# A change to a kernel

A Trainium2 kernel in raw Bass. Each change is traced through the code before it is run; then its result is given, and at the end why.

## The inputs

From the reference program:

~~~python
kernel_name = 'mk_seq_preln_d2_jaxref_r8_327f8a'
~~~

The reference program's inputs, by name, type and shape:

~~~text
L0_attn_h: float32 [4, 1024, 128]
L0_attn_W0: float32 [128, 384]
L0_attn_W1: float32 [128, 384]
L0_ffn_router_w: float32 [128, 8]
L0_ffn_router_b: float32 [8]
L0_ffn_W1: float32 [8, 128, 512]
L0_ffn_b1: float32 [8, 512]
L0_ffn_W2: float32 [8, 512, 128]
L0_ffn_b2: float32 [8, 128]
L1_attn_rms1_w: float32 [128]
L1_attn_rms2_w: float32 [128]
L1_attn_in_proj_w: float32 [512, 128]
L1_attn_conv_w: float32 [256, 4]
L1_attn_conv_b: float32 [256]
L1_attn_x_proj_w: float32 [40, 256]
L1_attn_dt_proj_w: float32 [256, 8]
L1_attn_dt_proj_b: float32 [256]
L1_attn_A_log: float32 [256, 16]
L1_attn_D_skip: float32 [256]
L1_attn_out_proj_w: float32 [128, 256]
L1_attn_fc1_w: float32 [256, 128]
L1_attn_fc1_b: float32 [256]
L1_attn_fc2_w: float32 [256, 256]
L1_attn_fc2_b: float32 [256]
L1_attn_fc3_w: float32 [128, 256]
L1_attn_fc3_b: float32 [128]
L1_ffn_wqkv: float32 [2, 128, 1536]
L1_ffn_q_scale: float32 [2, 64]
L1_ffn_k_scale: float32 [2, 64]
L1_ffn_wo: float32 [2, 512, 128]
L1_ffn_ln_g: float32 [2, 128]
L1_ffn_ln_b: float32 [2, 128]
L1_ffn_w1: float32 [2, 128, 682]
L1_ffn_b1: float32 [2, 682]
L1_ffn_w2: float32 [2, 341, 128]
L1_ffn_b2: float32 [2, 128]
~~~

## The kernel

This version passes the check below. Parts that the changes do not touch are left out, as marked.

~~~python
from collections import namedtuple
from contextlib import ExitStack
import numpy as np
import concourse.bass as bass
from concourse import mybir
F32 = mybir.dt.float32
BF16 = mybir.dt.bfloat16
U32 = mybir.dt.uint32
ACT = mybir.ActivationFunctionType
ALU = mybir.AluOpType
AX_X = mybir.AxisListType.X
P = 128
SEQS = 4
T = 1024
CH = 512
CHUNKS = T // CH
ALL = SEQS * T
# ... lines 18 to 20 left out
def done(t):
    return t + 1 + PRIME
def freed(t):
    return t - 1 + PRIME
def cols(t, width=CH):
    return bass.ds(t * width, width)
# ... lines 27 to 51 left out
def layer_norm(nc, mem, name, source, into, shifted=False, rms_into=None, loads=(), arriving=None):
# ... lines 53 to 58 left out
    with ExitStack() as ctx:
        def sb(what, shape):
            return ctx.enter_context(nc.sbuf_tensor(f"{name}_{what}", shape, F32))
# ... lines 62 to 66 left out
        bank = [ctx.enter_context(nc.psum_tensor(f"{name}_bank{n}", [P, CH], F32)) for n in range(8)]
        loaded, moved, centred, squared, variance, logged, rooted, through = semaphores(
            ctx, nc, name, "loaded moved centred squared variance logged rooted through")
        arrived = semaphores(ctx, nc, name, "arrived0 arrived1 arrived2 arrived3")
        block = ctx.enter_context(nc.Block())
        if loads:
            @block.sync
            def _(sp):
                if arriving is not None:
                    for t in range(ALL // CH):
                        if t >= AHEAD:
                            sp.wait_ge(arrived[t % AHEAD], 16 * (t // AHEAD))
                        sp.dma_start(source[:, cols(t)], arriving[:, cols(t)]).then_inc(arrived[t % AHEAD], 16)
# ... lines 80 to 86 left out
        def _(pe):
            for n in (centred, variance):
                pe.sem_inc(n, AHEAD)
            for b in range(0, ALL // (AHEAD * CH)):
                for m in range(AHEAD + 1):
                    if m < AHEAD:
# ... lines 93 to 98 left out
                        else:
                            of = source[:, cols(t)]
# ... lines 101 to 131 left out
        def _(dve):
# ... lines 133 to 136 left out
            for b in range(0, ALL // (AHEAD * CH)):
                if shifted:
                    for m in range(AHEAD):
                        t, k = b * AHEAD + m, m % CHUNKS
                        of_sequence = bass.ds(b * (AHEAD // CHUNKS) + m // CHUNKS, 1)
                        for rows, on in ((slice(0, 64), 0), (slice(64, 128), 1)):
                            last = nc.vector.tensor_copy(hs[rows, of_sequence, on + k * CH:on + (k + 1) * CH],
                                                         source[rows, cols(t)])
                        last.then_inc(moved, 1)
                for m in range(AHEAD):
                    t = b * AHEAD + m
                    dve.wait_ge(rooted, raised(t))
                    if kinds == 2:
                        nc.vector.tensor_tensor(rms_into[:, cols(t)], bank[m][:], rstd[:, m, 1], ALU.mult)
                    nc.vector.tensor_tensor(into[:, cols(t)], bank[m][:], rstd[:, m, 0], ALU.mult
# ... lines 152 to 156 left out
def return_and_norm(ctx, nc, mem, name, bank, source, into, rms_into):
    centre, mean, ident = mem["centre"], mem["mean"], mem["ident"]
    returned = mem["returned"]
    RING = 4
    CHUNKS_IN = ALL // CH
    square = mem["u"][:, 0, 0:ALL // 2].rearrange("p (n c) -> p n c", n=RING)
    log = mem["u"][:, 1].rearrange("p (n k c) -> p n k c", n=RING, k=2)
    rstd = mem["z"][:, 0].rearrange("p (n k c) -> p n k c", n=RING, k=2)
    back, added, centred, squared, variance, logged, rooted, through = semaphores(
        ctx, nc, name, "back added centred squared variance logged rooted through")
# ... lines 167 to 169 left out
    def tensor_program():
        for i in range(CHUNKS_IN + 2):
            t = lagging(i, 0)
            if t is not None:
                pe.wait_ge(returned[t], 16)
                if t >= RING:
                    pe.wait_ge(logged, t - RING + 1)
                to = bank[RING + t % RING][:].rearrange("q (p j) -> q j p", j=CH // P)
# ... lines 178 to 181 left out
            if t is not None:
                pe.wait_ge(added, t + 1)
                if t >= RING:
                    pe.wait_ge(through, t - RING + 1)
                nc.tensor.matmul(bank[t % RING][:], centre[:], source[:, cols(t)], start=True, stop=True
                                 ).then_inc(centred, 1)
            t = lagging(i, 2)
            if t is not None:
                pe.wait_ge(squared, t + 1)
                nc.tensor.matmul(bank[RING + t % RING][:], mean[:], square[:, t % RING], start=True, stop=True
                                 ).then_inc(variance, 1)
    def scalar_program():
        act.preload_act_table_set("natural_log_exp_and_others")
        for i in range(CHUNKS_IN + 1):
            t = lagging(i, 0)
            if t is not None:
                act.wait_ge(centred, t + 1)
                if t >= RING:
                    act.wait_ge(variance, t - RING + 1)
                nc.scalar.activation(square[:, t % RING], bank[t % RING][:], ACT.Square).then_inc(squared, 1)
            t = lagging(i, 1)
            if t is not None:
                act.wait_ge(variance, t + 1)
                nc.scalar.activation(log[:, t % RING, 0], bank[RING + t % RING][:], ACT.Ln, bias=EPS_LN)
                nc.scalar.activation(log[:, t % RING, 1], bank[RING + t % RING][:], ACT.Ln,
                                     scale=1.0 + EPS_RMS, bias=EPS_RMS * EPS_LN).then_inc(logged, 1)
                act.wait_ge(logged, t + 1)
                if t >= RING:
                    act.wait_ge(through, t - RING + 1)
                nc.scalar.activation(rstd[:, t % RING], log[:, t % RING], ACT.Exp, scale=-0.5).then_inc(rooted, 1)
    def vector_program():
        for i in range(CHUNKS_IN + 2):
            t = lagging(i, 0)
            if t is not None:
                dve.wait_ge(back, t + 1)
                nc.vector.tensor_tensor(source[:, cols(t)], source[:, cols(t)], bank[RING + t % RING][:], ALU.add
                                        ).then_inc(added, 1)
            t = lagging(i, 2)
            if t is not None:
                dve.wait_ge(rooted, t + 1)
                nc.vector.tensor_tensor(rms_into[:, cols(t)], bank[t % RING][:], rstd[:, t % RING, 1], ALU.mult)
                nc.vector.tensor_tensor(into[:, cols(t)], bank[t % RING][:], rstd[:, t % RING, 0], ALU.mult
# ... lines 224 to 227 left out
def min_gru(ctx, nc, mem, dram):
    x = mem["x"]
    LAYERS = ((0, 0), (1, 2))
    def sb(name, shape, dt=F32):
        return ctx.enter_context(nc.sbuf_tensor(f"gru_{name}", shape, dt))
# ... lines 233 to 237 left out
    cand, update, keep, gate, value, scan, mix = (
        of.rearrange("p (l k c) -> p l k c", l=2, k=2) for of in (
            mem["u"][:, 0, 0:ALL // 2], mem["u"][:, 0, ALL // 2:], mem["u"][:, 1, 0:ALL // 2], mem["u"][:, 1, ALL // 2:],
            mem["z"][:, 1, 0:ALL // 2], mem["z"][:, 1, ALL // 2:], mem["dt"][:, 1, ALL // 2:]))
    bank = [[ctx.enter_context(nc.psum_tensor(f"gru_bank{layer}{g}", [P, CH], F32)) for g in range(3)]
            for layer in range(2)]
    names = "gates cand update gate keep low fed value scan off gated h".split()
# ... lines 245 to 251 left out
    def tensor_program(behind):
        prime(pe, "gates")
        def step(b, k, live):
            for layer, lag in LAYERS:
                if live(lag):
# ... lines 257 to 259 left out
                    pe.wait_ge(s["fed"][layer], freed(t + 1))
                    pe.wait_ge(s["keep"][layer], freed(t + 1))
                    for g in range(3):
                        last = nc.tensor.matmul(bank[layer][g][:], w[:, layer, g], h[layer][:, cols(t)],
# ... lines 264 to 267 left out
    def scalar_program(between, behind):
        prime(act, "cand update gate keep")
        def step(b, k, live):
            for layer, lag in LAYERS:
                if live(lag):
                    t = b * 2 + k - lag
                    act.wait_ge(s["gates"][layer], done(t))
                    act.wait_ge(s["h"][layer], freed(t))
# ... lines 276 to 283 left out
    def gpsimd_program(between, behind):
        prime(pool, "off")
        pool.sem_inc(x_done, PRIME)
        def step(b, k, live):
            if live(3):
                t = b * 2 + k - 3
                pool.wait_ge(s["h"][1], done(t))
                nc.gpsimd.tensor_tensor(x[:, cols(t)], x[:, cols(t)], mix[:, 1, 1 - k], ALU.add
                                        ).then_inc(x_done, 1)
            between(b * 2 + k)
            for layer, lag in LAYERS:
                if live(lag):
                    t = b * 2 + k - lag
                    pool.wait_ge(s["scan"][layer], done(t))
                    if layer == 0:
                        pool.wait_ge(s["h"][0], freed(t))
                    else:
                        pool.wait_ge(x_done, freed(t))
                    nc.gpsimd.tensor_tensor(mix[:, layer, k], scan[:, layer, k], h[layer][:, cols(t)],
# ... lines 303 to 305 left out
    def vector_program(between, behind):
        prime(dve, "low fed value scan gated h")
        def step(b, k, live):
            scanned = [(layer, b * 2 + k - lag) for layer, lag in LAYERS if live(lag)]
            def feed(layer, t):
                dve.wait_ge(s["cand"][layer], done(t))
                nc.vector.tensor_scalar(cand[:, layer, k], cand[:, layer, k], 0.5, None, ALU.min
                                        ).then_inc(s["low"][layer], 1)
                dve.wait_ge(s["low"][layer], done(t))
# ... lines 315 to 319 left out
            for layer, t in mixed:
                dve.wait_ge(s["off"][layer], done(t))
                dve.wait_ge(s["keep"][layer], done(t))
                nc.vector.tensor_tensor(mix[:, layer, 1 - k], mix[:, layer, 1 - k], keep[:, layer, 1 - k],
                                        ALU.mult).then_inc(s["gated"][layer], 1)
            for layer, t in mixed:
                dve.wait_ge(s["gated"][layer], done(t))
                to = h[1][:, cols(t)] if layer == 0 else mix[:, 1, 1 - k]
                nc.vector.tensor_tensor(to, mix[:, layer, 1 - k], h[layer][:, cols(t)], ALU.add
# ... lines 329 to 332 left out
            for layer, t in scanned:
                dve.wait_ge(s["fed"][layer], done(t))
                dve.wait_ge(s["update"][layer], done(t))
                nc.vector.tensor_tensor(value[:, layer, k], value[:, layer, k], update[:, layer, k], ALU.mult
                                        ).then_inc(s["value"][layer], 1)
            for layer, t in scanned:
                dve.wait_ge(s["value"][layer], done(t))
                dve.wait_ge(s["gate"][layer], done(t))
                dve.wait_ge(s["off"][layer], freed(t))
                start = 0.0 if k == 0 else scan[:, layer, 0, CH - 1:CH]
                if k == 1:
                    dve.wait_ge(s["scan"][layer], freed(t + 1))
                nc.vector.tensor_tensor_scan(scan[:, layer, k], gate[:, layer, k], value[:, layer, k], start,
                                             ALU.mult, ALU.add).then_inc(s["scan"][layer], 1)
# ... lines 347 to 370 left out
def gru_and_experts(nc, mem, dram):
    with ExitStack() as ctx:
        def sb(name, shape):
            return ctx.enter_context(nc.sbuf_tensor(f"moe_{name}", shape, F32))
# ... lines 375 to 392 left out
def experts(ctx, nc, mem, dram, w, loads, gru):
    x, mean, ident, centre = mem["x"], mem["mean"], mem["ident"], mem["centre"]
    LAST_CHUNK = 2 * SEQS - 1
    def sb(name, shape, dt=F32):
        return ctx.enter_context(nc.sbuf_tensor(f"moe_{name}", shape, dt))
    w1, w2, b1, b2, router, router_b, order, before, ones, index, numbers, edge = (w[name] for name in (
        "w1", "w2", "b1", "b2", "router", "router_b", "order", "before", "ones", "index", "numbers", "edge"))
# ... lines 400 to 436 left out
    bank = [ctx.enter_context(nc.psum_tensor(f"moe_bank{n}", [P, CH], F32)) for n in range(2)]
# ... lines 438 to 467 left out
        for n, (to, of) in enumerate(loads):
# ... lines 469 to 498 left out
    def _(pe):
# ... lines 500 to 575 left out
        for b in range(0, PAIRS):
            for g in range(2):
                n = b * 2 + g
                pe.wait_ge(loaded[g], (b + 1) * 16 * GROUP)
                pe.wait_ge(s["columns"], freed(n))
# ... lines 581 to 583 left out
            for m in range(2 * GROUP + 1):
                if m < 2 * GROUP:
# ... lines 586 to 590 left out
                    pe.wait_ge(s["act"], freed(i))
# ... lines 592 to 596 left out
                if m >= 1:
                    i = b * 2 * GROUP + m - 1
                    g, j = divmod(m - 1, GROUP)
                    if j == 0:
                        pe.wait_ge(s["out"], freed(b * 2 + g))
# ... lines 602 to 615 left out
    def _(act):
        for name in "columns act".split():
            act.sem_inc(s[name], PRIME)
        def squared(p, k):
# ... lines 620 to 625 left out
            nc.scalar.activation(centred[:, t % 2], of[:], ACT.Copy).then_inc(s["squared"], 1)
# ... lines 627 to 638 left out
        def turned(p, k):
# ... lines 640 to 643 left out
            for j in range(PER):
                last = nc.scalar.activation(rows[:, t * PER + j, 0:P], bank[TURN[p]][:, j * P:(j + 1) * P], ACT.Copy,
# ... lines 646 to 681 left out
        for b in range(0, PAIRS):
            for g in range(2):
                act.wait_ge(s["columns_turned"], done(b * 2 + g))
                nc.scalar.activation(columns[:, g], bank[g][:], ACT.Copy).then_inc(s["columns"], 1)
            for m in range(2 * GROUP):
                i = b * 2 * GROUP + m
                act.wait_ge(s["up"], done(i))
                act.wait_ge(s["down"], freed(i))
# ... lines 690 to 737 left out
    def _(dve):
# ... lines 739 to 744 left out
        def ready():
            dve.wait_ge(small, 16 * SMALL)
            nc.vector.tensor_copy(empty[:, :, P], numbers[:, TOKEN_TILES:].broadcast_to([P, GROUP]))
            nc.vector.tensor_copy(rows[:, :, P], numbers[:, 0:TOKEN_TILES]).then_inc(s["cleared_tile"], 1)
            nc.vector.tensor_scalar(slots_before[:], index[:], float(P), None, ALU.mult)
            nc.vector.tensor_scalar(chosen[0][:, :, 0], edge[:, :, 0], 1.0 / P, None, ALU.mult
                                    ).then_inc(s["edges"], 1)
        def choose(p):
# ... lines 753 to 758 left out
            nc.vector.tensor_tensor(logits, of_logits(p), rstd[:, p % 2, 0:n].unsqueeze(2).broadcast_to([P, n, E]),
                                    ALU.mult).then_inc(s["scaled"], 1)
            dve.wait_ge(s["scaled"], p + 1)
            nc.vector.tensor_tensor(logits, logits, router_b[:].unsqueeze(1).broadcast_to([P, n, E]),
# ... lines 763 to 766 left out
            nc.vector.tensor_tensor(logits, logits, best.unsqueeze(2).broadcast_to([P, n, E]),
                                    ALU.is_equal).then_inc(s["same"], 1)
            dve.wait_ge(s["same"], p + 1)
            nc.vector.tensor_tensor(logits, logits, order[:].unsqueeze(1).broadcast_to([P, n, E]),
                                    ALU.mult).then_inc(s["preferred"], 1)
# ... lines 772 to 774 left out
            nc.vector.tensor_tensor(to[:, :, 1:].rearrange("p e j -> p j e"), logits,
                                    best.unsqueeze(2).broadcast_to([P, n, E]), ALU.is_equal
# ... lines 777 to 780 left out
            nc.vector.tensor_tensor_scan(earlier[p][:].rearrange("p e j -> p (e j)"),
                                         going[len(FRONTS[p])][:].rearrange("p e j -> p (e j)"),
                                         to[:].rearrange("p e j -> p (e j)"), 0.0,
                                         ALU.mult, ALU.add).then_inc(s["earlier"], 1)
# ... lines 785 to 787 left out
        def place(p):
# ... lines 789 to 791 left out
            nc.vector.tensor_tensor(placed, of_rank(p), chosen[p][:, :, 1:].rearrange("p e j -> p j e"), ALU.mult
# ... lines 793 to 813 left out
        nc.vector.tensor_tensor(further[:], filled_regions.unsqueeze(2)
                                .broadcast_to([1, E, TOKEN_TILES]), edge[0:1], ALU.is_gt).then_inc(s["fills"], 1)
# ... lines 816 to 818 left out
        nc.vector.tensor_tensor_scan(ends[:], ones[0:1, 0:E], blocks[:], 0.0, ALU.mult, ALU.add
                                     ).then_inc(s["ends"], 1)
        nc.vector.tensor_scalar(blocks[:], blocks[:], -float(P), float(REGION), ALU.mult, ALU.add
                                ).then_inc(s["shift"], 1)
        dve.wait_ge(s["ends"], 1)
        nc.vector.tensor_tensor(passed[:], index[0:1].unsqueeze(2).broadcast_to([1, BLOCKS, E]),
                                ends[:].unsqueeze(1).broadcast_to([1, BLOCKS, E]), ALU.is_ge
# ... lines 826 to 830 left out
        nc.vector.tensor_tensor(passed[:], passed[:], blocks[:].unsqueeze(1).broadcast_to([1, BLOCKS, E]),
                                ALU.mult).then_inc(s["shifted"], 1)
# ... lines 833 to 842 left out
        def pick(b, m):
            i = b * 2 * GROUP + m
            half = m % 4
            if m % GROUP == 0:
# ... lines 847 to 849 left out
                nc.vector.scalar_tensor_tensor(spare[:, g], slot_rows[:, g, :, P], float(ALL),
                                               slots_before[:, own], ALU.is_ge, ALU.mult
# ... lines 852 to 855 left out
            dve.wait_ge(s["up"], freed(i))
# ... lines 857 to 861 left out
        def result(b, g):
            dve.wait_ge(s["emptied"], freed(b * 2 + g))
# ... lines 864 to 878 left out
        dve.wait_ge(s["emptied"], freed(2 * PAIRS - 1))
        for of, first in ((5, 0), (4, GROUP // 2)):
# ... lines 881 to 886 left out
        nc.vector.tensor_scalar(in_w, in_w, mem["rms_w"][:, 0:1], None, ALU.mult)
        returning.vector_program()
SSM = ("zeroed decay_ready u_in uz raw tap z conv0 conv1 "
       "conv u dbc low hi rest1 mid rest2 parts dtraw size small dtlog dt")
SCAN = ("dtu c da0 da1 dbu state0 state1 carried seen seen_apart y gated out branch "
        "weights fc3 fc1_folded squared power logged rstd normed up hidden0 half hidden1 down x "
        "centred spread_squared variance spread_logged rooted ready operands")
STATES = 16
CHUNK_STEPS = STATES
ALL_STEPS = 2 * SEQS * STATES
POST = STATES + 4
LAST_STEP = POST + (2 * SEQS - 1) * STATES + 16
# ... lines 899 to 902 left out
def up_to(n, each=1):
    return (n + 1) * each
def apart_through(i):
    return i // STATES * len(APART) + sum(n <= i % STATES for n in APART)
# ... lines 907 to 910 left out
MAMBA = (("dbc_w", "dbc_w", [P, 2, P], F32), ("out_w", "out_w", [P, 2, P], F32),
         ("rms_w", "rms1", [P, 1], F32), ("conv_w", "conv_w", [P, 2, 4], F32), ("conv_b", "conv_b", [P, 2], F32),
         ("skip", "skip", [P, 2], F32), ("a_log", "a_log", [P, 2, STATES], F32), ("dt_w", "dt_w", [P, 2 * P], F32),
         ("unit", "unit", [P, 1], F32))
def mamba_weights(ctx, nc):
    return {name: ctx.enter_context(nc.sbuf_tensor(f"ssm_{name}", shape, dt)) for name, _, shape, dt in MAMBA}
# ... lines 917 to 919 left out
def home(ctx, nc):
    return {name: ctx.enter_context(nc.sbuf_tensor(f"home_{name}", [P, 2, ALL], F32)) for name in ("dt", "u", "z")}
def mamba_and_attention(nc, mem, dram):
    ident, branch = mem["ident"], mem["branch"]
    x, mean, centre = mem["x"], mem["mean"], mem["centre"]
    RING = 4
    B_RING = 3
    C0, DA0, Y0, W0, W1 = 1, 2, 4, 6, 7
    with ExitStack() as ctx:
        ring = ExitStack()
        def kept(name, shape):
            return ctx.enter_context(nc.sbuf_tensor(f"ssm_{name}", shape, F32))
# ... lines 932 to 941 left out
        pick = sb("pick", [P, STATES, P], BF16)
        skip_w = sb("skip_w", [P, 2, P])
        decay = sb("decay", [P, 2, STATES])
        fc3 = dbc_w
        parts = sb("parts", [P, ALL], BF16)
        dtu = sb("dtu", [P, 2, 2, CH])
        b_all = sb("b_all", [P, B_RING, CH])
        c_all = sb("c_all", [P, 2, CH])
        dbu = sb("dbu", [P, RING, 2, CH])
        state = sb("state", [P, RING, 2, CH])
        seen = sb("seen", [P, 2, 2, CH])
        carry = sb("carry", [P, STATES, 2])
        shared = dbu[:].rearrange("p (a b) h c -> p a (b h c)", a=2)
        raw = [shared[:, :, k * 2 * CH:k * 2 * CH + 3 + CH] for k in range(CHUNKS)]
        conv = state
        low = c_all
        rest = dtu[:, 1]
        b_rows = nc.dram_tensor("ssm_b_rows", (2 * STATES, ALL), F32, kind="Internal").ap()
        size = seen
        pair = [ring.enter_context(nc.psum_tensor(f"ssm_bank{n}", [P, 2, CH], F32)) for n in range(4)]
        bank = [pair[n // 2][:, n % 2] for n in range(8)]
# ... lines 963 to 965 left out
        b_loaded = semaphores(ctx, nc, "scan", "b_loaded0 b_loaded1 b_loaded2")
# ... lines 967 to 970 left out
        def posted(i, at):
            t, phase = divmod(i - POST - at, STATES)
            return t if phase == 0 and 0 <= t < 2 * SEQS else None
        def real(i):
            return 0 <= i < ALL_STEPS
        def attended(i):
            g, phase = divmod(i - OPENS, EVERY)
            return g if phase == 0 and g >= 0 else None
        def attended_through(i):
            return (i - OPENS) // EVERY + 1
        @block.sync
        def _(sp):
            def load_b(i):
                t, n = divmod(i, STATES)
                if real(i - B_RING):
                    sp.wait_ge(r["dbu"], up_to(i - B_RING))
                    sp.wait_ge(b_loaded[i % B_RING], 16 * (i // B_RING))
                if n == 0:
                    sp.wait_ge(b_stored[t % 2], 16 * (2 + t // 2))
                sp.dma_start(b_all[:, i % B_RING], b_rows[n:n + 1, t * CH:(t + 1) * CH].partition_broadcast(P)
                             ).then_inc(b_loaded[i % B_RING], 16)
            for to, name in ((pick, "pick"), (fc1, "fc1"), (fc2, "fc2"), (rms2, "rms2"), (mlp_b, "mlp_b")):
                sp.dma_start(to[:], dram[name]).then_inc(r["weights"], 16)
            for t in range(2 * SEQS):
                sp.wait_ge(s["low"], done(t))
                sp.dma_start(b_rows[:, t * CH:(t + 1) * CH], low[0:2 * STATES, t % 2]).then_inc(b_stored[t % 2], 16)
# ... lines 997 to 1003 stand in the diff
            loads = attend_loads(mem, dram, 0) + attend_loads(mem, dram, 1)
            FROM = POST + (SEQS - 1) * STATES + 24
# ... lines 1006 to 1011 stand in the diff
                    load_b(i)
                if real(i - 2) and (i - 2) % STATES in APART:
                    t, n = divmod(i - 2, STATES)
                    a = apart_through(i - 2) - 1
                    if a >= 2:
                        sp.wait_ge(r["seen_apart"], a - 1)
                        sp.wait_ge(c_loaded[a % 2], 16 * (a // 2))
                    sp.dma_start(c_all[:, a % 2], b_rows[STATES + n:STATES + n + 1, t * CH:(t + 1) * CH]
                                 .partition_broadcast(P)).then_inc(c_loaded[a % 2], 16)
                if i == FROM:
                    sp.wait_ge(r["ready"], SEQS)
                if FROM <= i < FROM + len(loads):
                    to, of = loads[i - FROM]
                    sp.dma_start(to, of).then_inc(r["operands"], 16)
            for to, of in loads[ALL_STEPS + 2 - FROM:]:
                sp.dma_start(to, of).then_inc(r["operands"], 16)
            sp.wait_ge(r["operands"], OPERANDS)
            sp.wait_ge(r["weights"], 80)
            sp.wait_ge(r["fc3"], 16)
            for m, n in enumerate(b_loaded):
                sp.wait_ge(n, 16 * len(range(m, ALL_STEPS, B_RING)))
# ... lines 1033 to 1036 left out
        def _(pe):
            for name in "u_in uz dbc dtraw".split():
                pe.sem_inc(s[name], PRIME)
            for b in range(0, SEQS):
                for k in range(2):
                    t = b * 2 + k
                    pe.wait_ge(s["z"], freed(t))
                    for m, made in enumerate((None, "u_in", None, "uz")):
                        last = nc.tensor.matmul(bank[4 * k + m][:], in_w[:, m * P:(m + 1) * P], x0[:, cols(t)],
# ... lines 1046 to 1049 left out
            for b in range(0, SEQS):
                for k in range(2):
                    t = b * 2 + k
                    pe.wait_ge(s["u"], done(t))
                    pe.wait_ge(s["rest1"], freed(t))
                    for half in range(2):
                        last = nc.tensor.matmul(bank[k][:], dbc_w[:, half], u[:, half, cols(t)],
                                                start=half == 0, stop=half == 1)
                    last.then_inc(s["dbc"], 1)
                for k in range(2):
                    t = b * 2 + k
                    pe.wait_ge(s["low"], done(t))
                    pe.wait_ge(s["dt"], freed(t))
                    if t == 1:
                        pe.wait_ge(s["z"], done(2 * SEQS - 1))
                    for half in range(2):
                        last = nc.tensor.matmul(bank[2 + 2 * k + half][:], dt_w[:, half * P:(half + 1) * P],
                                                low[:, k], start=True, stop=True)
                    last.then_inc(s["dtraw"], 1)
            pe.wait_ge(s["parts"], done(2 * SEQS - 1))
            pe.wait_ge(r["weights"], 80)
            pe.wait_ge(s["dt"], done(2 * SEQS - 1))
            for i in range(LAST_STEP + 1):
                if real(i - 3) and (i - 3) % STATES not in APART:
                    t, n = divmod(i - 3, STATES)
                    if real(i - 4):
                        pe.wait_ge(r["seen"], here_through(i - 4))
                    nc.tensor.matmul(bank[C0][:], pick[:, n], chunk_of(parts, t), start=True, stop=True
                                     ).then_inc(r["c"], 1)
                if real(i - 4):
                    t, n = divmod(i - 4, STATES)
# ... lines 1081 to 1090 left out
                    for half in range(2):
                        last = nc.tensor.matmul(bank[Y0 + half][:], ident[:], seen[:, n % 2, half],
                                                start=n == 0, stop=n == STATES - 1)
# ... lines 1094 to 1143 left out
                                     ).then_inc(r["centred"], 1)
                t = posted(i, 15)
                if t is not None:
                    pe.wait_ge(r["spread_squared"], up_to(t))
                    nc.tensor.matmul(bank[W0][:], mean[:], chunk_of(dt[:, 0], t), start=True, stop=True
                                     ).then_inc(r["variance"], 1)
                if i == OPENS + BEHIND:
                    attend.tensor_start()
                if attended(i - BEHIND) is not None:
                    attend.tensor_step(attended(i - BEHIND))
            for g in range(attended_through(LAST_STEP - BEHIND), LAST + 1):
                attend.tensor_step(g)
        @block.scalar
        def _(act):
            for name in "raw tap z u low hi size small dtlog".split():
                act.sem_inc(s[name], PRIME)
            for n in b_stored:
                act.sem_inc(n, 16)
            act.wait_ge(s["zeroed"], 1)
            def reduced(b):
                for k in range(2):
# ... lines 1165 to 1173 stand in the diff
                    act.wait_ge(s["u_in"], done(t))
                    act.wait_ge(s["conv"], freed(t))
                    act.wait_ge(s["raw"], freed(t + 1))
                    if k == 1:
                        nc.scalar.activation(raw[1][:, :, 0:3], raw[0][:, :, CH:CH + 3], ACT.Copy)
                    for half in range(2):
                        last = nc.scalar.activation(raw[k][:, half, 3:3 + CH], bank[4 * k + half][:], ACT.Copy)
                    last.then_inc(s["raw"], 1)
                    act.wait_ge(s["u"], freed(t))
                    for half in range(2):
                        last = nc.scalar.activation(conv[:, k, half], bank[4 * k + half][:], ACT.Identity,
                                                    scale=conv_w[:, half, 3:4], bias=conv_b[:, half:half + 1])
                    last.then_inc(s["tap"], 1)
                    act.wait_ge(s["uz"], done(t))
                    for half in range(2):
                        last = nc.scalar.activation(z[:, half, cols(t)], bank[4 * k + 2 + half][:], ACT.Silu)
                    last.then_inc(s["z"], 1)
                else:
                    reduced(0)
                if live(1):
                    act.wait_ge(s["conv"], done(t - 1))
                    act.wait_ge(s["zeroed"], 1)
                    for half in range(2):
                        last = nc.scalar.activation(u[:, half, cols(t - 1)], conv[:, 1 - k, half], ACT.Silu)
# ... lines 1198 to 1200 left out
            for b in range(0, SEQS):
                if b >= 1:
                    reduced(b)
                for k in range(2):
                    t = b * 2 + k
                    act.wait_ge(s["dtraw"], done(t))
                    act.wait_ge(s["dt"], freed(t))
# ... lines 1208 to 1221 left out
            for i in range(LAST_STEP + 1):
                if real(i - 2):
                    t, n = divmod(i - 2, STATES)
# ... lines 1225 to 1229 left out
                if real(i - 3) and (i - 3) // STATES % 2 == 0:
                    t, n = divmod(i - 3, STATES)
                    act.wait_ge(r["state1"], up_to(i - 3))
                    nc.scalar.activation(carry[:, n], state[:, n % RING, :, CH - 1], ACT.Copy
                                         ).then_inc(r["carried"], 1)
                t = posted(i, 2)
                if t is not None:
# ... lines 1237 to 1239 left out
                    nc.scalar.activation(chunk_of(branch, t), bank[W0][:], ACT.Copy).then_inc(r["branch"], 1)
# ... lines 1241 to 1259 left out
                    nc.scalar.activation(chunk_of(x, t), bank[W0][:], ACT.Identity, bias=mlp_b[:, 4:5]
                                         ).then_inc(r["x"], 1)
                t = posted(i, 14)
                if t is not None:
                    act.wait_ge(r["centred"], up_to(t))
                    nc.scalar.activation(chunk_of(dt[:, 0], t), bank[W1][:], ACT.Square
                                         ).then_inc(r["spread_squared"], 1)
                t = posted(i, 16)
                if t is not None:
                    act.wait_ge(r["variance"], up_to(t))
                    log_and_root(t, W0, None, r["spread_logged"], r["rooted"])
                if attended(i - BEHIND) is not None:
                    attend.scalar_step(attended(i - BEHIND))
            for g in range(attended_through(LAST_STEP - BEHIND), LAST + 1):
                attend.scalar_step(g)
        @block.gpsimd
        def _(pool):
            def increments(t):
                pool.wait_ge(s["dt"], done(t))
                if t >= 2:
# ... lines 1280 to 1300 stand in the diff
                        pool.wait_ge(s["dt"], done(2 * SEQS - 1))
                    pool.wait_ge(r["state1"], up_to(j))
                    a = apart_through(j) - 1
                    pool.wait_ge(c_loaded[a % 2], 16 * (a // 2 + 1))
                    if real(j - 2):
                        pool.wait_ge(r["y"], up_to(j - 2))
                    nc.gpsimd.tensor_tensor(seen[:, j % 2], state[:, j % RING],
                                            c_all[:, a % 2:a % 2 + 1].broadcast_to([P, 2, CH]), ALU.mult
                                            ).then_inc(r["seen_apart"], 1)
                if attended(i - AHEAD) is not None:
                    attend.gpsimd_step(attended(i - AHEAD))
            for g in range(attended_through(LAST_STEP - AHEAD), LAST + 1):
                attend.gpsimd_step(g)
        @block.vector
        def _(dve):
            for name in "conv0 conv1 conv rest1 mid rest2 parts dt".split():
                dve.sem_inc(s[name], PRIME)
            nc.vector.memset(raw[0][:, :, 0:3], 0.0).then_inc(s["zeroed"], 1)
            for half in range(2):
                nc.vector.tensor_scalar(skip_w[:, half], ident[:], skip[:, half:half + 1], None, ALU.mult)
            nc.vector.tensor_scalar(decay[:], a_log[:], -1.0, None, ALU.mult).then_inc(s["decay_ready"], 1)
            for b in range(0, SEQS):
                for k in range(2):
                    t = b * 2 + k
                    dve.wait_ge(s["tap"], done(t))
                    for tap, finished in ((2, "conv0"), (1, "conv1"), (0, "conv")):
                        for half in range(2):
                            at = raw[k][:, half, tap:tap + CH]
                            last = nc.vector.scalar_tensor_tensor(conv[:, k, half], at,
                                                                  conv_w[:, half, tap:tap + 1],
                                                                  conv[:, k, half], ALU.mult, ALU.add)
# ... lines 1332 to 1335 left out
            nc.vector.tensor_scalar(fc1[:], fc1[:], rms2[:, 0:1], None, ALU.mult).then_inc(r["fc1_folded"], 1)
            for b in range(0, SEQS):
                for k in range(2):
                    t = b * 2 + k
                    dve.wait_ge(s["hi"], done(t))
                    nc.vector.tensor_tensor(rest[64:128, k], bank[k][64:128, :], parts[64:128, cols(t)], ALU.subtract
                                            ).then_inc(s["rest1"], 1)
                    dve.wait_ge(s["rest1"], done(t))
                    nc.vector.tensor_scalar(parts[64:128, cols(t)], rest[64:128, k], 1.0, None, ALU.mult).then_inc(s["mid"], 1)
                    dve.wait_ge(s["mid"], done(t))
                    nc.vector.tensor_tensor(rest[96:128, k], rest[96:128, k], parts[96:128, cols(t)], ALU.subtract
                                            ).then_inc(s["rest2"], 1)
                    dve.wait_ge(s["rest2"], done(t))
                    nc.vector.tensor_scalar(parts[96:128, cols(t)], rest[96:128, k], 1.0, None, ALU.mult).then_inc(s["parts"], 1)
                for k in range(2):
                    t = b * 2 + k
                    dve.wait_ge(s["dtlog"], done(t))
                    for half in range(2):
                        last = nc.vector.scalar_tensor_tensor(dt[:, half, cols(t)], bank[2 + 2 * k + half][:], 0.0,
                                                              size[:, k, half], ALU.max, ALU.add)
                    last.then_inc(s["dt"], 1)
            for i in range(LAST_STEP + 1):
                t = posted(i, -2)
                if t is not None:
                    dve.wait_ge(r["y"], up_to(t * STATES + STATES - 1))
                    for half in range(2):
                        at = chunk_of(z[:, half], t)
                        last = nc.vector.tensor_tensor(at, bank[Y0 + half][:], at, ALU.mult)
                    last.then_inc(r["gated"], 1)
                t = posted(i, 3)
                if t is not None:
                    dve.wait_ge(r["rstd"], up_to(t))
                    dve.wait_ge(r["branch"], up_to(t))
                    nc.vector.tensor_tensor(chunk_of(dt[:, 0], t), chunk_of(branch, t), bank[W1][:], ALU.mult
                                            ).then_inc(r["normed"], 1)
                t = posted(i, 15)
                if t is not None:
                    dve.wait_ge(r["rooted"], up_to(t))
                    nc.vector.tensor_tensor(chunk_of(branch, t), bank[W1][:], chunk_of(dt[:, 1], t), ALU.mult
                                            ).then_inc(r["ready"], 1)
                if real(i):
                    t, n = divmod(i, STATES)
                    dve.wait_ge(r["dbu"], up_to(i))
                    if t % 2 == 1:
                        dve.wait_ge(r["carried"], t // 2 * STATES + n + 1)
                    if real(i - RING):
                        if (i - RING) % STATES in APART:
                            dve.wait_ge(r["seen_apart"], apart_through(i - RING))
                        if (i - RING) // STATES % 2 == 0:
                            dve.wait_ge(r["carried"], (i - RING) // (2 * STATES) * STATES + (i - RING) % STATES + 1)
                    for half in range(2):
                        dve.wait_ge(r[f"da{half}"], up_to(i))
                        start = 0.0 if t % 2 == 0 else carry[:, n, half:half + 1]
                        nc.vector.tensor_tensor_scan(state[:, i % RING, half], bank[DA0 + half][:],
                                                     dbu[:, i % RING, half], start, ALU.mult, ALU.add
                                                     ).then_inc(r[f"state{half}"], 1)
                j = i - 1
                if real(j) and j % STATES not in APART:
                    dve.wait_ge(r["state1"], up_to(j))
# ... lines 1395 to 1397 left out
                    nc.vector.tensor_tensor(seen[:, j % 2], state[:, j % RING],
                                            bank[C0][:].unsqueeze(1).broadcast_to([P, 2, CH]),
                                            ALU.mult).then_inc(r["seen"], 1)
# ... lines 1401 to 1426 left out
def attend_operands(ctx, nc, mem):
    def sb(name, shape, dt=F32):
        return ctx.enter_context(nc.sbuf_tensor(f"ffn_{name}", shape, dt))
# ... lines 1430 to 1469 left out
        for to, of in ((0, 32), (32, 0)):
# ... lines 1471 to 1479 left out
def attention(ctx, nc, mem, dram, r):
    x, branch, ident, centre, mean = (mem[name] for name in ("x", "branch", "ident", "centre", "mean"))
    def sb(name, shape, dt=F32):
        return ctx.enter_context(nc.sbuf_tensor(f"at_{name}", shape, dt))
# ... lines 1484 to 1513 left out
    sp, pe, act, pool, dve = nc.sync, nc.tensor, nc.scalar, nc.gpsimd, nc.vector
    LAST_CHUNK_OF_ALL = ALL_CHUNKS - 1
    def real(n):
        return 0 <= n < ALL_TILES
# ... lines 1518 to 1628 left out
    def values(c, parts):
        for p in parts:
# ... lines 1631 to 1635 left out
    def down(c, parts):
        for p in parts:
# ... lines 1638 to 1641 left out
        if parts[-1] == PARTS_OF_HID - 1:
            last.then_inc(s["down"], 1)
    def tensor_step(g):
# ... lines 1645 to 1708 left out
        if real(n):
# ... lines 1710 to 1713 left out
            if n == 0:
                pe.wait_ge(s["masks"], 32)
                for parity in range(2):
                    nc.tensor.matmul(scores[:, parity].rearrange("p (h j) -> p h j", h=4), eye16[:],
                                     mask[:, 1:2].broadcast_to([P, 4, TILE]),
# ... lines 1719 to 1790 left out
    def scalar_step(g):
        n = g - OUT
        if real(n):
# ... lines 1794 to 1797 left out
            nc.scalar.activation(oT[:, :, :, at:at + TILE], one[:].rearrange("p (a m t) -> p a m t", a=2, m=2), ACT.Copy
                                 ).then_inc(s["oT_copied"], 1)
        n = g - SCORE
        if real(n):
# ... lines 1802 to 1804 left out
            nc.scalar.activation(qT[:, n % 2], two[:, 0].rearrange("p (m t) -> p m t", m=4), ACT.Copy
# ... lines 1806 to 1809 left out
            last = nc.scalar.activation(kT[:, :, at:at + TILE], turned, ACT.Copy)
            if n % PER_CHUNK == PER_CHUNK - 1:
                last = nc.scalar.activation(kT[:, :, 0:WINDOW], turned[:, :, WINDOW:TILE], ACT.Copy)
# ... lines 1813 to 1820 left out
        if real(n) and n >= 1:
# ... lines 1822 to 1825 left out
            nc.scalar.activation(scores[:].rearrange("p a (h j) -> p (a h) j", h=4),
                                 mask[:, opening:opening + 1].broadcast_to([P, HEADS, TILE]), ACT.Copy
# ... lines 1828 to 1841 left out
        if real(g):
# ... lines 1843 to 1847 left out
            nc.scalar.activation(qk[g % 2], two[:].rearrange("p a n -> p (a n)"), ACT.Copy
# ... lines 1849 to 1854 left out
            nc.scalar.activation(v[:, g % HELD], one[:], ACT.Copy).then_inc(s["v_copied"], 1)
# ... lines 1856 to 1864 left out
        if real(n):
# ... lines 1866 to 1870 left out
            nc.scalar.activation(pT[:].rearrange("p h j -> p (h j)"), two[:].rearrange("p a n -> p (a n)"),
                                 ACT.Copy).then_inc(s["pT_copied"], 1)
        if real(g):
            squares(g)
    def gpsimd_step(g):
# ... lines 1876 to 1882 left out
        if real(m):
            pool.wait_ge(s["inv"], up_to(m))
            nc.gpsimd.tensor_tensor(prob[m % 2], prob[m % 2],
                                    inv[:, m % 2].unsqueeze(2).broadcast_to([P, HEADS, TILE]), ALU.mult
                                    ).then_inc(s["weighted"], 1)
        if real(n):
            pool.wait_ge(s["added"], up_to(n))
            pool.wait_ge(s["rnorm"], up_to(n))
            nc.gpsimd.tensor_tensor(heads, heads,
                                    rnorm[:, n % 2].unsqueeze(2).broadcast_to([P, 2 * HEADS, HEAD]),
                                    ALU.mult).then_inc(s["scaled"], 1)
# ... lines 1894 to 1904 left out
    def tables(layer):
        for n in range(2):
            nc.vector.tensor_tensor(turn[layer][:, n], turn[layer][:, n],
                                    scales[:, layer, n].unsqueeze(1).broadcast_to([P, TILES, 2, HEAD]),
                                    ALU.mult).then_inc(s["tables"], 1)
    def fold():
# ... lines 1911 to 1916 left out
        for layer in range(LAYERS):
            last = nc.vector.tensor_scalar(w1[:, layer], w1[:, layer], ln_g[:, layer:layer + 1], None,
                                           ALU.mult)
        last.then_inc(s["folded"], 1)
    def prods(c, parts):
        for p in parts:
# ... lines 1923 to 1925 left out
            nc.vector.scalar_tensor_tensor(hidden[p][0:size], glu[VALUE_BANK[p]][0:size, :],
                                           b1[0:size, c // LAYER_CHUNKS, 0, p:p + 1], hidden[p][0:size],
                                           ALU.add, ALU.mult).then_inc(s["prod"], 1)
# ... lines 1929 to 1937 left out
    def vector_step(g):
        n = g - NORM
        if real(n):
# ... lines 1941 to 1953 left out
            for m in range(2):
                of = qk[n % 2][:, m * INNER:(m + 1) * INNER].rearrange("p (h d) -> p h d", d=HEAD)
                to = direct[:, n % TURNED, m * INNER:(m + 1) * INNER].rearrange("p (h d) -> p h d", d=HEAD)
                nc.vector.tensor_tensor(
                    to, of, table[:, 0, n % TILES, m:m + 1].broadcast_to([P, HEADS, HEAD]), ALU.mult)
            for half in range(2):
                h0, h1 = 32 * half, 32 * (1 - half)
                for m in range(2):
                    of = qk[n % 2][:, m * INNER:(m + 1) * INNER].rearrange("p (h d) -> p h d", d=HEAD)
                    to = crossed[n % 2][:, m * INNER:(m + 1) * INNER].rearrange("p (h d) -> p h d", d=HEAD)
                    last = nc.vector.tensor_tensor(
                        to[:, :, h0:h0 + 32], of[:, :, h1:h1 + 32],
                        table[:, 1, n % TILES, m:m + 1, h0:h0 + 32].broadcast_to([P, HEADS, 32]), ALU.mult)
# ... lines 1967 to 1996 left out
        if c is not None:
# ... lines 1998 to 2000 left out
            nc.vector.tensor_tensor(normed, glu[WO_BANK][:], rstd[:], ALU.mult).then_inc(s["normed"], 1)
# ... lines 2002 to 2004 left out
        if real(n):
# ... lines 2006 to 2013 left out
            nc.vector.tensor_tensor(prob[n % 2], of,
                                    peak[:, n % 2].unsqueeze(2).broadcast_to([P, HEADS, TILE]),
# ... lines 2016 to 2033 left out
def shape_constants():
# ... lines 2035 to 2039 left out
    pick = pick[:, STATES:]
# ... lines 2041 to 2124 left out
~~~

## The check

Each version is built for the chip and then run in the instruction-level simulator with its race detector on. The run must end, and the outputs must be finite and agree with the reference within bounds. A version can fail by a data race, a semaphore race, a deadlock, NaN or inf, wrong values, a read of memory that it has not written, or a refusal by the build. The simulator fills memory that was never written with NaN and refuses most reads of bytes that still belong to an earlier tile.

## Change 1, to the kernel above

~~~diff
--- before.py
+++ after.py
@@ -997,7 +997,7 @@
                 if t == 0:
                     for n in range(B_RING):
                         load_b(n)
-                if t == 2:
+                if t == 4:
                     load_b(B_RING)
             sp.wait_ge(s["dbc"], done(2 * SEQS - 1))
             sp.dma_start(fc3[:], dram["fc3"]).then_inc(r["fc3"], 16)
@@ -1006,6 +1006,7 @@
             for i in range(ALL_STEPS + 2):
                 if i == B_RING + 1:
                     sp.wait_ge(s["dtraw"], done(2 * SEQS - 1))
+                    sp.wait_ge(s["hi"], done(2 * SEQS - 1))
                     for m in b_stored:
                         sp.wait_ge(m, 16 * (1 + SEQS))
                 if real(i) and i > B_RING:
@@ -1165,9 +1166,9 @@
                     t = b * 2 + k
                     act.wait_ge(s["dbc"], done(t))
                     act.wait_ge(s["dtraw"], freed(t))
+                    act.wait_ge(s["hi"], freed(t))
                     act.wait_ge(b_stored[k], b * 16 + 16)
                     nc.scalar.activation(low[:, k], bank[k][:], ACT.Identity, bias=unit[:]).then_inc(s["low"], 1)
-                    nc.scalar.activation(parts[:, cols(t)], bank[k][:], ACT.Copy).then_inc(s["hi"], 1)
             def step(b, k, live):
                 t = b * 2 + k
                 if live(0):
@@ -1280,21 +1281,38 @@
                     pool.wait_ge(r["dbu"], up_to((t - 1) * STATES - 1))
                 nc.gpsimd.tensor_tensor(dtu[:, t % 2], dt[:, :, t * CH:(t + 1) * CH], u[:, :, t * CH:(t + 1) * CH],
                                         ALU.mult).then_inc(r["dtu"], 1)
+            def spread_high(t):
+                pool.wait_ge(s["low"], done(t))
+                nc.gpsimd.tensor_copy(parts[:, cols(t)], low[:, t % 2]).then_inc(s["hi"], 1)
+            for t in range(4):
+                spread_high(t)
             increments(0)
             pool.wait_ge(s["conv"], done(2 * SEQS - 1))
+            def increment(i):
+                t = i // STATES
+                if i % STATES == 0:
+                    pool.wait_ge(r["dtu"], up_to(t))
+                pool.wait_ge(b_loaded[i % B_RING], 16 * (i // B_RING + 1))
+                if real(i - RING):
+                    pool.wait_ge(r["state1"], up_to(i - RING))
+                nc.gpsimd.tensor_tensor(dbu[:, i % RING], dtu[:, t % 2],
+                                        b_all[:, i % B_RING:i % B_RING + 1, :].broadcast_to([P, 2, CH]), ALU.mult
+                                        ).then_inc(r["dbu"], 1)
+            increment(0)
+            increment(1)
+            spread_high(4)
+            spread_high(5)
+            increment(2)
+            spread_high(6)
+            spread_high(7)
+            increment(3)
             for i in range(LAST_STEP + 1):
                 if real(i):
                     t, n = divmod(i, STATES)
-                    if n == 0:
-                        pool.wait_ge(r["dtu"], up_to(t))
                     if n == STATES // 2 and t + 1 < 2 * SEQS:
                         increments(t + 1)
-                    pool.wait_ge(b_loaded[i % B_RING], 16 * (i // B_RING + 1))
-                    if real(i - RING):
-                        pool.wait_ge(r["state1"], up_to(i - RING))
-                    nc.gpsimd.tensor_tensor(dbu[:, i % RING], dtu[:, t % 2],
-                                            b_all[:, i % B_RING:i % B_RING + 1, :].broadcast_to([P, 2, CH]), ALU.mult
-                                            ).then_inc(r["dbu"], 1)
+                    if i >= RING:
+                        increment(i)
                 j = i - 2
                 if real(j) and j % STATES in APART:
                     if j == APART[0]:
~~~

### Trace

1. The diff, hunk by hunk.
   - SP store loop: `load_b(B_RING)`, that is `load_b(3)`, moves from t=2 to t=4. It touches `b_all[:, 0]`, `b_loaded[0]`, `r["dbu"]`.
   - SP scan loop: a wait on `s["hi"]` for `done(7)` is added at i=4. It guards `c_all`, of which `low` is an alias.
   - ACT `reduced`: a wait on `hi`, `freed(t)`, is added. The copy of `bank[k]` into `parts`, which raised `hi`, is removed.
   - Pool: `spread_high(t)` copies `low[:, t % 2]` (fp32, SBUF) into `parts` (bf16, SBUF) and raises `hi`. `increment(i)` holds the old dbu product. 0..3 are emitted before the loop, interleaved with `spread_high`; the loop starts at RING.

2. Operand legality. GpSimd may not touch PSUM, and the Trainium skill's PSUM page makes that absolute. The new copy reads `low`, which is `c_all`, an SBUF tensor [P, 2, CH] in F32, and writes `parts`, `sb("parts", [P, ALL], BF16)`. Both sides are [P, 512] and `tensor_copy` is an ordinary Pool operation with a cast. No PSUM operand appears. The bytes of `low` are written by ACT under `low`, and the copy waits `s["low"]`, `done(t)`.

3. Does the value stay the same? The old copy took `bank[k]` plainly; `low` is `Identity` with `bias=unit[:]`. So `parts` now carries bank + unit. On rows where `unit` is 0 the sum equals the bank. B and C rows already reach `b_rows` from `low[0:2 * STATES]`, so unit must be 0 there. The rows that `pick` selects include copies of C from which DVE forms residuals: `bank[k][64:128] - parts[64:128]`. If `unit` is nonzero on a row that `pick` reads, C is wrong; if on another row, the matmul multiplies a finite value by zero. The contents of `unit` and most of `pick` are left out. `unit` feeds the `dt_w` matmul, whose bias row is naturally not a C row. Rounding of the hi part is compensated by the residual, which DVE takes against the stored bf16. This remains a modest doubt about F.

4. The priming of `hi`. ACT still does `act.sem_inc(s["hi"], PRIME)` while Pool now makes the other increments. Can a wait be met by a wrong mix? Pool's first increment follows `low` `done(0)`, which ACT raises after all its primes on its queue. So the prime comes before any Pool increment. The values PRIME+1.. come only from Pool, in t order.

5. Reuse of `low`. Its readers for t are PE (dt matmul), the SP store and now Pool. ACT before t=2 waits `dtraw` `freed(2)` = 1+PRIME (t=0 done), `hi` 1+PRIME (t=0 copied), and `b_stored[0]` 32 (store 0 landed). For t=7: `hi` 6+PRIME, so t=5 is copied; `b_stored[1]` 64, that is stores 1, 3, 5 on the prime of 16. All three readers are covered.
   The later reuse as `c_all` by DMA follows SP's waits on dtraw(7), `hi` `done(7)` and both b_stored at 80, set at i=4. An earlier `c_all` load would need APART to hold 0 or 1, and that tuple is left out. This same guard position also protects the unchanged PE and store reads, so the new hi wait covers Pool wherever those are covered.

6. PSUM `bank[k]`. ACT reads it for low; DVE reads partitions 64 to 127 after `hi` `done(t)`. Because hi(t) follows low(t), ACT's read ends before DVE's begins, so ACT and DVE do not collide in the bank. PE writes dbc(t) after `rest1` `freed(t)`, that is rest1(t-2), after hi(t-2), after low(t-2). At the scan start PE waits `parts` `done(7)`, which carries low(7) too. The removed ACT read took no other ordering away in the printed lines.

7. `parts` itself. Pool writes all 128 partitions of column t, then DVE rewrites 64:128 and 96:128 after `hi`. PE reads after `parts` `done(7)`, itself after hi(7), which also covers rows 0 to 63. Pool writes each column only once, so no later `hi` copy reuses it.

8. Deadlock, first trips. Pool begins with `spread_high(0..3)`, needing low(0..3). low(2) needs dbc(2), which needs rest1(0), which needs hi(0): given. It needs dtraw(0), and ACT must pass dtlog(0), dtlog(1) of b=0, fed by PE's dtraw(0), (1) from low(0), (1). low(3) likewise. None waits for dbu. Then `increments(0)` needs dt(0), and DVE reaches it after hi(0), hi(1). conv(7) is earlier on DVE.

9. Middle trips. `increment(0)` needs dtu(0) and `b_loaded[0]` at 16; SP issues loads 0..2 after store 0, each waiting at most `b_stored[0]` ≥ 32, which store 0 gives. `increment(1)` needs `b_loaded[1]` 16. SP at t=4 issues store 4, then `load_b(3)` waits `dbu` ≥ 1 and `b_loaded[0]` ≥ 16. low(4) needs hi(2), dbc(4), store 2: none depends on dbu. dbu(0) depends only on low 0..3. So SP passes. Had the load stayed at t=2, store 3 would only have waited for low(3)-dependent work: low(3) needs store 1, but low(5) needs store 3, and dbu(0) needs only low(3). The move is thus harmless either way.

10. Last trips. hi(4), hi(5) need low(4), low(5); low(5) needs store 3, already issued. `increment(2)` needs load 2. dbc(6) needs rest1(4), from hi(4). low(6) needs store 4, issued before `load_b(3)`; low(7) needs store 5, issued after it, released by dbu(0). Then hi(6), hi(7), and `increment(3)` needs `b_loaded[0]` 32 from load 3. SP waits dbc(7), satisfied after rest1(5), then at i=4 hi(7), which precedes increment(3) and needs nothing from load 4. `load_b(4)` waits dbu ≥ 2. No cycle.

11. Aliases under the early products. `dbu` is `raw`'s storage; the `conv` wait at `done(7)` still precedes `increment(0)`, so DVE's reads of raw are over, and ACT's raw writes precede them. `rest` is `dtu[:, 1]`; `increments(0)` writes `dtu[:, 0]` only. `increments(1)` comes at i=8 after `increment(7)` waited state1 for 3, and DVE's scans follow all its rest work. `seen`/`size` keeps its dt(7) wait.

12. Loop body. For i=4 `increment(4)` waits `state1` for 0 and `b_loaded[1]` 32. At i=16, n=0, the dtu wait for t=1 is kept inside `increment`. The last, i=127, is guarded by `real(i)`. Counts of dbu stay one per i, in order. Pool to Pool through SBUF: `increment(0)` reads dtu after its semaphore; each core also stays on its own partitions.

13. Weighing. No cycle, no uncovered reader and no illegal operand was found. The riskiest new access is Pool's read of `low`, closed against ACT by `act.wait_ge(s["hi"], freed(t))` and against the C loads by SP's `hi` wait for `done(7)`. What stays open is the bias `unit` entering `parts`, whose table is left out. The forecast is a pass, with wrong values as the remaining risk.

Verdict before the run: it passes the check (chance of passing: 87 in 100).

### Result

The version passed the check.

## Why change 1 passed

A near version failed with a data race:

~~~text
RaceCondition: Single-core race (core 0)
WRITE(ssm_c_all) without proper synchronization with prior op READ(ssm_c_all) which is Pool instruction #112, but this WRITE is only synchronized with Pool instructions through #110. The current op is SDMA packets on HWDGE queue of SP (qSPDynamicHW) engines 0,1,2,3,4,5,6,7,8,9,10,11,12,13,14,15 (#118 on engine 0).
Prior Instruction I-14532 :  PL TensorCopy wait:S[ssm_low]>=9 out=[dt.bfloat16@ssm_parts_set+3072:[[4096, 128], [1, 512]]] in=[dt.float32@ssm_c_all_set:[[1024, 128], [1, 512]]]  update:S[ssm_hi]++1
[cut]
~~~

From that version to this one:

~~~diff
--- before.py
+++ after.py
@@ -1007,4 +1007,5 @@
                 if i == B_RING + 1:
                     sp.wait_ge(s["dtraw"], done(2 * SEQS - 1))
+                    sp.wait_ge(s["hi"], done(2 * SEQS - 1))
                     for m in b_stored:
                         sp.wait_ge(m, 16 * (1 + SEQS))
~~~

Moving the `parts` copy to Pool adds a third reader of `low`, whose storage is `c_all`. The weakest place is SP's first C load into it. That load is kept right by `sp.wait_ge(s["hi"], done(2 * SEQS - 1))`, the only line by which the near version differs.

The near version's message names I-14532, a Pool TensorCopy from `ssm_c_all_set` at offset 0 to `ssm_parts_set+3072`. Since 3072 = 6 × 512, this is `spread_high(6)`. Its wait of 9 equals `done(6)`, so PRIME is 2.

Without the line, SP's other waits reach only `hi(5)`. `low(7)` waits `hi` `freed(7)`, and `dbc(7)` waits `rest1(5)`, which follows `hi(5)`. That fits "only synchronized with Pool instructions through #110", likely `spread_high(5)`. `spread_high(6)` and `spread_high(7)` were free to be still reading. The stores and PE's reads were already covered by `b_stored` and `dtraw`.

Before change 1 no such wait was needed, because ACT's copy into `parts` read `bank[k]` and not `low`.

The deciding rule comes from the message and the code: a write needs a wait that covers every earlier reader on another engine. The DMA page of the Trainium skill adds that the DMA engines do not wait on semaphores, so the wait belongs on the issuing sequencer.

On a chip. No chip run of this version is shown, and a pass in the simulator leaves that open.

The trace in hindsight. The forecast was right. Step 5 decided it: it counted Pool among the readers of `low` and closed the C loads with the `hi` wait at `done(7)`, which the near version's race confirms.

Step 9 is false in "dbu(0) depends only on low 0..3" and "dbu(0) needs only low(3)". Pool also waits `s["conv"]` at `done(7)`, `dt(0)` through `increments(0)`, and `b_loaded[0]` at 16. None of these needs `load_b(3)`, so its conclusion of no cycle stands.

Step 3 rested on the left-out contents of `unit` and `pick`; the pass settles that doubt for the checked inputs. Step 5 left APART open; the message shows a C load that came too early in the near version.

To carry over. When a copy is moved to another engine and given a new source buffer, list every later writer of that storage under all its names, and check that each is ordered after the last of the new reads of the bytes it overwrites, not merely after an earlier one implied by other semaphores.
